# A change to a kernel

A Trainium2 kernel in raw Bass. Each change is traced through the code before it is run; then its result is given, and at the end why.

## The inputs

From the reference program:

~~~python
kernel_name = 'mk_prb_d4_jaxref_r8_68fd24'
~~~

The reference program's inputs, by name, type and shape:

~~~text
L0_attn_x: float32 [1, 1024, 256]
L0_attn_wq: float32 [256, 256]
L0_attn_wk: float32 [256, 256]
L0_attn_wv: float32 [256, 256]
L0_attn_wo: float32 [256, 256]
L0_attn_fq1_w: float32 [16, 16]
L0_attn_fq1_b: float32 [16]
L0_attn_fq2_w: float32 [16, 16]
L0_attn_fq2_b: float32 [16]
L0_attn_fk1_w: float32 [16, 16]
L0_attn_fk1_b: float32 [16]
L0_attn_fk2_w: float32 [16, 16]
L0_attn_fk2_b: float32 [16]
L0_attn_norm_w: float32 [16]
L0_ffn_gate_cp: float32 [2033]
L0_ffn_up_cp: float32 [2033]
L0_ffn_down_cp: float32 [2033]
L1_attn_wq: float32 [256, 2048]
L1_attn_wk: float32 [256, 2048]
L1_attn_wv: float32 [256, 2048]
L1_attn_wo: float32 [2048, 256]
L1_ffn_gate_w: float32 [256, 7]
L1_ffn_expert_bias: float32 [7]
L1_ffn_shared_w1: float32 [1, 256, 256]
L1_ffn_shared_w2: float32 [1, 128, 256]
L1_ffn_routed_w1: float32 [7, 256, 256]
L1_ffn_routed_w2: float32 [7, 128, 256]
L2_attn_Wi: float32 [256, 256]
L2_attn_Wf: float32 [256, 256]
L2_attn_Wg: float32 [256, 256]
L2_attn_Wo: float32 [256, 256]
L2_attn_g_norm_weight: float32 [256]
L2_ffn_weight: float32 [256, 256]
L2_ffn_bias: float32 [256]
L3_attn_W_in: float32 [256, 256]
L3_attn_b_in: float32 [256]
L3_attn_W_gx: float32 [8, 32, 16]
L3_attn_b_gx: float32 [8, 16]
L3_attn_W_ga: float32 [8, 32, 16]
L3_attn_b_ga: float32 [8, 16]
L3_attn_a_real: float32 [128]
L3_attn_a_imag: float32 [128]
L3_attn_W_out: float32 [256, 256]
L3_attn_b_out: float32 [256]
L3_ffn_w_gate_up: float32 [2048, 256]
L3_ffn_w_proj: float32 [256, 1024]
~~~

## The kernel

This version passes the check below. Parts that the changes do not touch are left out, as marked.

~~~python
import numpy as np
from contextlib import ExitStack
import concourse.bass as bass
from concourse import mybir
F32 = mybir.dt.float32
F32R = mybir.dt.float32r
BF16 = mybir.dt.bfloat16
U8 = mybir.dt.uint8
I32 = mybir.dt.int32
ALU = mybir.AluOpType
ACT = mybir.ActivationFunctionType
AX = mybir.AxisListType
P = 128
T, D = 1024, 256
NT = T // P
KD = D // P
BW = 512
NB = T // BW
TPB = BW // P
# ... lines 20 to 32 left out
ER = 7
E1 = ER + 1
CAP = T // ER
ROUNDS, REST = CAP // 8, CAP % 8
assert ROUNDS % 2 == 0 and REST and ROUNDS // 2 < H1
PAD = -4.0
TAKEN = -2.0
# ... lines 40 to 66 left out
def build(nc, dram, out):
    ctx = ExitStack()
    with ctx:
        def sb(name, cols, dt=F32, parts=P):
            return ctx.enter_context(nc.sbuf_tensor(name, [parts, cols], dt))
        def sem(name):
            return ctx.enter_context(nc.semaphore(name))
# ... lines 74 to 80 left out
        stats = sb("stats", NT * 6)[:, :].rearrange("p (t s) -> p t s", t=NT)
        mv = sb("mv", NT * 2)[:, :].rearrange("p (t s) -> p t s", t=NT)
        lnw = sb("lnw", NT)[:, :]
        minus_half = sb("minus_half", TPB)[:, :]
# ... lines 85 to 91 left out
        arena = sb("arena", ARENA)
        zone = sb("zone", ZONE)
        ps = [ctx.enter_context(nc.psum_tensor(f"bank{b}", [P, BW], F32))[:, :] for b in range(8)]
# ... lines 95 to 110 left out
        bank_full = [sem(f"bank{b}_full") for b in range(8)]
        uses, counts, left_by, turn = [0] * 8, {}, [None] * 8, [0]
        class Group:
            pass
        def group(ready, bank=None):
            g, b = Group(), turn[0] % 8 if bank is None else bank
            turn[0] += bank is None
            uses[b] += 1
            counts[ready] = counts.get(ready, 0) + 1
            g.ps, g.full_sem, g.full = ps[b], bank_full[b], (bank_full[b], uses[b])
            g.ready_sem, g.ready, g.free = ready, (ready, counts[ready]), left_by[b]
# ... lines 122 to 127 left out
        def step(ins, done):
            ins.then_inc(done, 1)
            counts[done] = counts.get(done, 0) + 1
            return counts[done]
        x_loaded, const_loaded, spline_loaded, mask_loaded = (
            sem("x_loaded"), sem("const_loaded"), sem("spline_loaded"), sem("mask_loaded"))
        lA_loaded, lB_loaded, lD_loaded, rows_loaded, raw_loaded = (
            sem("lA_loaded"), sem("lB_loaded"), sem("lD_loaded"), sem("rows_loaded"), sem("raw_loaded"))
        dve_done, act_done, pool_done = sem("dve_done"), sem("act_done"), sem("pool_done")
        ln_var, ln_inv, xn_ready, xT_ready, x_added = (
            sem("ln_var"), sem("ln_inv"), sem("xn_ready"), sem("xT_ready"), sem("x_added"))
        spl_x, spl_first, spl_done = sem("spl_x"), sem("spl_first"), sem("spl_done")
        raw0_ready, v0_ready, f2_ready, f1_ready = (
            sem("raw0_ready"), sem("v0_ready"), sem("f2_ready"), sem("f1_ready"))
        kpar_ready, ktok_ready, st_ready, kv_read, kvbd_ready = (
            sem("kpar_ready"), sem("ktok_ready"), sem("st_ready"), sem("kv_read"), sem("kvbd_ready"))
        silu_ready, hid_ready, osq_ready, oms_ready, ostd_ready, on_ready, oT_ready = (
            sem("silu_ready"), sem("hid_ready"), sem("osq_ready"), sem("oms_ready"), sem("ostd_ready"),
            sem("on_ready"), sem("oT_ready"))
        w16_cast, tern_sum, tern_signs, tern_ready, wT3_ready = (
            sem("w16_cast"), sem("tern_sum"), sem("tern_signs"), sem("tern_ready"), sem("wT3_ready"))
        cs_loaded, wqk_loaded, wv_loaded, wo_loaded = (
            sem("cs_loaded"), sem("wqk_loaded"), sem("wv_loaded"), sem("wo_loaded"))
        aff_ready, score_ready, wsel_ready, wcol_ready, topk = (
            sem("aff_ready"), sem("score_ready"), sem("wsel_ready"), sem("wcol_ready"), sem("topk"))
        rope_half, qk_ready, v1_ready, smax_ready, exp_done, rinv_ready, prob_ready, pT_ready, oT1_ready = (
            sem("rope_half"), sem("qk_ready"), sem("v1_ready"), sem("smax_ready"), sem("exp_done"),
            sem("rinv_ready"), sem("prob_ready"), sem("pT_ready"), sem("oT1_ready"))
        w1e_loaded, w2e_loaded = [sem("w1e_loaded0"), sem("w1e_loaded1")], [sem("w2e_loaded0"), sem("w2e_loaded1")]
        esilu_ready, ehid_ready = sem("esilu_ready"), sem("ehid_ready")
        id16_ready, ln3_ready, b2q_ready, beats_clear = (
            sem("id16_ready"), sem("ln3_ready"), sem("b2q_ready"), sem("beats_clear"))
        bw_ready, bwT_ready, gate2_ready, scan_in, scan_sq, ms2_ready, std2_ready, z2_ready = (
            sem("bw_ready"), sem("bwT_ready"), sem("gate2_ready"), sem("scan_in"), sem("scan_sq"),
            sem("ms2_ready"), sem("std2_ready"), sem("z2_ready"))
        xh_ready, gate3_ready, cplx, cplx_act, col3, h3_ready, hsq_ready, ms3_ready, std3_ready, rst_loaded = (
            sem("xh_ready"), sem("gate3_ready"), sem("cplx"), sem("cplx_act"), sem("col3"), sem("h3_ready"),
            sem("hsq_ready"), sem("ms3_ready"), sem("std3_ready"), sem("rst_loaded"))
# ... lines 166 to 172 stand in the diff
            sem("xT_hi"), sem("wqk_hi"), sem("wqk_split"), sem("wo_hi"), sem("wo_split"), sem("raw_kept"), sem("oT1_hi"))
        w1e_hi, w1e_split = [sem("w1e_hi0"), sem("w1e_hi1")], [sem("w1e_split0"), sem("w1e_split1")]
        w2e_hi, w2e_split = [sem("w2e_hi0"), sem("w2e_hi1")], [sem("w2e_split0"), sem("w2e_split1")]
        eprod_ready, ehid_hi = sem("eprod_ready"), sem("ehid_hi")
        out_done = sem("out_done")
        m = Carve(arena0)
        lA = m.cols(A_END + A_END % 2)
        hid0_at = m.at
        win, phase = m.cols(SPB), m.cols(SPB)
        hid0 = Carve(arena0, hid0_at).grid(NI, T)
        m.at = hid0_at + NI * T
        f2s_at = m.at
        basis = m.cols(6 * P)
# ... lines 186 to 234 left out
        sT, sT0, wT1 = m.cols(T + 8)[0:ER, :], m.cols(T)[0:ER, :], m.cols(T)[0:ER, :]
        top8 = m.cols(8)[0:ER, :]
        wcol = m.grid(E1, NT)
# ... lines 238 to 245 left out
        xn2 = m.grid(NT, D)
# ... lines 247 to 253 left out
        c3 = [m.cols(T) for _ in range(15)]
# ... lines 255 to 279 left out
        g_down0 = groups(x_added, NT // 2)
        g_oT0 = groups(oT_ready, NB, KD)
        g_wo0 = groups(x_added, NT // 2)
# ... lines 283 to 285 left out
        g_sT = [group(topk, 6 + b) for b in range(NB)]
        HEAD0 = dict(uses=list(uses), added=counts[x_added], left=list(left_by))
        PER_HEAD = [3, 3, 2, 2, 2, 2, 3, 3]
        for b in range(8):
            uses[b] += PER_HEAD[b] * H1
        counts[x_added] += 4 * H1
        WSEL = dict(uses=uses[0])
        uses[0] += 1
        EXP0 = dict(uses=list(uses), added=counts[x_added])
        for b in range(8):
            uses[b] += 2 * (E1 // 2)
        counts[x_added] += E1 * 4
        left_by = [(x_added, counts[x_added])] * 8
# ... lines 299 to 302 left out
        g_ffn2 = groups(x_added, NT // 2)
        g_wT3 = groups(wT3_ready, TERN // (8 * P))
        g_ms2 = group(ms2_ready)
        g_wo2 = groups(x_added, NT // 2)
# ... lines 307 to 311 left out
        g_down3 = [group(x_added, b) for b in SUMS]
        g_ms3 = group(ms3_ready)
        g_out3 = groups(x_added, NT // 2)
        block = ctx.enter_context(nc.Block())
        @block.sync
        def _(sp):
# ... lines 318 to 326 left out
            sp.wait_ge(x_added, HEAD0["added"])
# ... lines 328 to 335 left out
            with sp.Fori(0, H1 - 1) as h:
                sp.wait_ge(wqk_split, h + 1)
                sp.dma_start(wqk, dram["qk"][h + 1]).then_inc(wqk_loaded, 16)
                sp.wait_ge(bank_full[1], h * 3 + (HEAD0["uses"][1] + 3))
# ... lines 340 to 342 left out
            with sp.Fori(0, E1 // 2 - 1) as i:
# ... lines 344 to 349 left out
            sp.wait_ge(*g_wo2[-1].ready)
# ... lines 351 to 356 left out
        def _(pe):
# ... lines 358 to 360 left out
            def turn_xn(layer, xn):
                for b in range(NB):
                    for k in range(KD):
                        g = g_xT[layer][b][k]
                        reuse(g)
                        for tt in range(TPB):
                            t = b * TPB + tt
# ... lines 368 to 467 left out
            for b in range(NB):
                for k in range(KD):
# ... lines 470 to 472 left out
                    for tt in range(TPB):
                        last = pe.transpose(g.ps[:, tok(tt)], o0[:, b * TPB + tt, tok(k)], ident)
                    last.then_inc(g.full_sem, 1)
            for p in range(NT // 2):
                pe.wait_ge(oT_ready, KD * (2 * p // TPB + 1))
                tall(g_wo0[p], p, lambda t: [(oT0[:, k, tok(t)], lA[:, A_O + k * D:A_O + (k + 1) * D]) for k in range(KD)])
# ... lines 479 to 488 left out
            def project_qk(h, j):
# ... lines 490 to 496 left out
                split_product(ps[j % 2], [(cut(parts(wqk2), ALL, tok(mm * KD + k)), cut(parts(xT1), ALL, k, slice(b * BW, (b + 1) * BW)))
                                          for k in range(KD)]).then_inc(bank_full[j % 2], 1)
            def project_v(h, j):
# ... lines 500 to 502 left out
                for tt in range(TPB):
                    for k in range(KD):
                        last = pe.matmul(ps[j][:, tok(tt)], xT[:, k, tok(j * TPB + tt)], wv1[:, k, :], start=(k == 0), stop=(k == KD - 1))
                last.then_inc(bank_full[j], 1)
            def scores(h):
                for g in range(4):
# ... lines 509 to 516 left out
                    last.then_inc(bank_full[2 + g % 2], 1)
            def turn_probs(h, g):
# ... lines 519 to 526 left out
                last.then_inc(bank_full[4 + g % 2], 1)
            def weigh_values(h, g):
                pe.wait_ge(pT_ready, h * 4 + (g + 1))
                if g % 2 == 0:
                    pe.wait_ge(x_added, h * 4 + (HEAD0["added"] - 1 + g // 2))
                if g == 0:
                    pe.wait_ge(v1_ready, h * 2 + 2)
                for tt in range(2):
                    t = 2 * g + tt
                    if t:
                        pe.matmul(ps[6 + g // 2][:, tok(t % TPB)], v1[:, t - 1, :], pT1[:, t, 0, :], start=True, stop=False)
                    last = pe.matmul(ps[6 + g // 2][:, tok(t % TPB)], v1[:, t, :], pT1[:, t, 1, :], start=(t == 0), stop=True)
                if g % 2:
                    last.then_inc(bank_full[6 + g // 2], 1)
            def project_out(h, p):
# ... lines 542 to 546 left out
                if p >= 2:
                    pe.wait_ge(x_added, h * 4 + (HEAD0["added"] + p - 1))
                for tt in range(2):
                    last = split_product(ps[6 + p % 2][:, tt * D:(tt + 1) * D], [(cut(parts(oT1), ALL, tok(2 * p + tt)), parts(wo2p))])
                last.then_inc(bank_full[6 + p % 2], 1)
            def head(h, more):
                scores(h)
                if more:
# ... lines 555 to 558 left out
                if more:
# ... lines 560 to 562 left out
                if more:
# ... lines 564 to 568 left out
                if more:
# ... lines 570 to 572 left out
                if more:
# ... lines 574 to 589 left out
            for b in range(NB):
                g = g_sT[b]
                reuse(g)
                for tt in range(TPB):
                    last = pe.transpose(g.ps[0:ER, tok(tt)], score[:, b * TPB + tt, :], ident)
# ... lines 595 to 597 left out
            with pe.Fori(0, H1 - 1) as h:
                head(h, True)
            head(H1 - 1, False)
            pe.wait_ge(wsel_ready, 1)
            pe.wait_ge(x_added, EXP0["added"])
            for t in range(NT):
                last = pe.transpose(ps[0][:, t * ER:(t + 1) * ER], wT1[:, tok(t)], ident[0:ER, 0:ER])
            last.then_inc(bank_full[0], 1)
            pe.wait_ge(wcol_ready, 1)
            with pe.Fori(0, E1 // 2) as i:
                for a in range(2):
                    pe.wait_ge(w1e_split[a], i + 1)
                    for j in range(4):
                        b, n = divmod(j, 2)
                        pe.wait_ge(x_added, i * 8 + (EXP0["added"] + 4 * a + j - 7))
                        split_product(ps[4 * a + j], [(cut(parts(w1e2[a]), ALL, tok(k * KD + n)), cut(parts(xT1), ALL, k, slice(b * BW, (b + 1) * BW)))
                                                      for k in range(KD)]).then_inc(bank_full[4 * a + j], 1)
                for a in range(2):
                    pe.wait_ge(w2e_split[a], i + 1)
                    for j in range(4):
# ... lines 618 to 620 left out
                        last.then_inc(bank_full[4 * a + j], 1)
            turn_xn(2, xn2)
# ... lines 623 to 662 left out
            for p in range(NT // 2):
                tall(g_wo2[p], p, lambda t: [(z2[:, k, tok(t)], lB[:, B_W + 3 * KD * D + k * D:B_W + 3 * KD * D + (k + 1) * D]) for k in range(KD)])
# ... lines 665 to 717 left out
            pe.wait_ge(h3_ready, 1)
# ... lines 719 to 722 left out
        def _(act):
# ... lines 724 to 753 left out
            for mm in range(4):
                for b in range(NB):
# ... lines 756 to 760 left out
                    if mm < KD:
                        act.activation(f2s[:, n % 2, :], g.ps, ACT.Identity, scale=DK0 ** -0.5, bias=small[:, 8:9]).then_inc(g.ready_sem, 1)
# ... lines 763 to 771 left out
            k = step(act.activation(small[:, 1:2], small[:, 0:1], ACT.Exp, scale=-1.0), act_done)
            act.wait_ge(act_done, k)
            act.activation(small[:, 2:3], small[:, 1:2], ACT.Ln, bias=ones[:, 0:1]).then_inc(ln3_ready, 1)
# ... lines 775 to 789 left out
            act.activation(oss[:, 1, :], oss[:, 0, :], ACT.Sqrt).then_inc(ostd_ready, 1)
            for b in range(NB):
                for k in range(KD):
                    g = g_oT0[b][k]
                    act.wait_ge(*g.full)
                    act.activation(oT0[:, k, b * BW:(b + 1) * BW], g.ps, ACT.Copy, scale=lA[:, A_COL + 4:A_COL + 5]).then_inc(g.ready_sem, 1)
# ... lines 796 to 801 left out
            def keep_v(h):
                for j in range(2):
                    act.wait_ge(bank_full[j], h * 3 + (HEAD0["uses"][j] + 3))
                    act.activation(v1[:, j * TPB:(j + 1) * TPB, :], ps[j].rearrange("p (t d) -> p t d", t=TPB), ACT.Copy).then_inc(v1_ready, 1)
            def keep_pT(h, g):
                act.wait_ge(bank_full[4 + g % 2], h * 2 + (HEAD0["uses"][4 + g % 2] + g // 2 + 1))
# ... lines 808 to 812 left out
            def keep_oT(h, b):
                act.wait_ge(bank_full[6 + b], h * 3 + (HEAD0["uses"][6 + b] + 1))
                act.activation(oT1[0][:, b * BW:(b + 1) * BW].bitcast(F32R), ps[6 + b], ACT.Copy).then_inc(oT1_hi, 1)
            def keep_raw(h, j):
                act.wait_ge(bank_full[j % 2], h * 3 + (HEAD0["uses"][j % 2] + j // 2 + 1))
# ... lines 818 to 820 left out
            def round_wqk(h):
                act.wait_ge(wqk_loaded, h * 16 + 16)
                if not isinstance(h, int) or h:
                    act.wait_ge(bank_full[1], h * 3 + (HEAD0["uses"][1] - 1))
                act.activation(wqk2[0].bitcast(F32R), wqk, ACT.Copy).then_inc(wqk_hi, 1)
            def round_wo(h):
                act.wait_ge(wo_loaded, h * 16 + 16)
                act.wait_ge(bank_full[7], h * 3 + HEAD0["uses"][7])
                act.activation(wo2p[0].bitcast(F32R), wo1, ACT.Copy).then_inc(wo_hi, 1)
            def head(h, more):
                if more:
                    round_wqk(h + 1)
                for g in range(4):
                    act.wait_ge(smax_ready, h * 4 + (g + 1))
                    for t in (2 * g, 2 * g + 1):
                        lo = P if t == 0 else 0
                        last = act.activation(S1[:, t, lo:], S1[:, t, lo:], ACT.Exp, scale=-1.0, bias=nmax[:, t:t + 1], accum_out=rsum[:, t:t + 1])
                    last.then_inc(exp_done, 1)
                    if more and g >= 2:
# ... lines 840 to 843 left out
                if more:
                    keep_raw(h + 1, 2)
                keep_pT(h, 2)
                if more:
# ... lines 848 to 851 left out
                if more:
# ... lines 853 to 860 left out
            with act.Fori(0, H1 - 1) as h:
                head(h, True)
            head(H1 - 1, False)
            with act.Fori(0, E1 // 2) as i:
                for a in range(2):
                    act.wait_ge(w1e_loaded[a], i * 16 + 16)
                    act.wait_ge(bank_full[4 * a + 3], i * 2 + EXP0["uses"][4 * a + 3])
# ... lines 868 to 871 left out
                for a in range(2):
                    for b in range(NB):
                        act.wait_ge(bank_full[4 * a + 2 * b + 1], i * 2 + (EXP0["uses"][4 * a + 2 * b + 1] + 1))
# ... lines 875 to 880 left out
            for n in range(3):
                for half in range(KD):
                    for b in range(NB):
# ... lines 884 to 886 left out
                        if n == 0:
                            act.activation(fa[:, half, at], g.ps, ACT.Sigmoid)
                            act.activation(fneg[:, half, at], g.ps, ACT.Sigmoid, scale=-1.0).then_inc(g.ready_sem, 1)
# ... lines 890 to 901 left out
            act.activation(ms2[:, 1, :], ms2[:, 0, :], ACT.Sqrt).then_inc(std2_ready, 1)
# ... lines 903 to 919 left out
            act.activation(c3[4], c3[3], ACT.Exp, scale=small[:, 4:5])
            act.activation(c3[5], c3[3], ACT.Exp, scale=small[:, 5:6]).then_inc(cplx_act, 1)
# ... lines 922 to 941 left out
            act.activation(c3[10], c3[8], ACT.Sin, scale=TWO_PI)
            k = step(act.activation(c3[9], c3[8], ACT.Abs), act_done)
            act.wait_ge(act_done, k)
            act.activation(c3[11], c3[9], ACT.Sin, scale=-TWO_PI, bias=small[:, 7:8]).then_inc(cplx_act, 1)
# ... lines 946 to 948 left out
            act.activation(c3[13], c3[7], ACT.Sin, scale=TWO_PI)
            k = step(act.activation(c3[12], c3[7], ACT.Abs), act_done)
            act.wait_ge(act_done, k)
            act.activation(c3[14], c3[12], ACT.Sin, scale=-TWO_PI, bias=small[:, 7:8]).then_inc(cplx_act, 1)
            keep_hidden(1)
            silu_of(2)
            act.wait_ge(cplx, 3)
            act.activation(c3[10], c3[9], ACT.Square, bias=ones[:, 0:1])
            act.activation(c3[11], c3[8], ACT.Square).then_inc(cplx_act, 1)
            keep_hidden(2)
            silu_of(3)
            act.wait_ge(cplx, 4)
            act.activation(c3[10], c3[10], ACT.Sqrt, bias=small[:, 9:10]).then_inc(cplx_act, 1)
# ... lines 962 to 968 stand in the diff
                keep_hidden(q)
            act.wait_ge(*g_ms3.ready)
            act.activation(ms3[:, 1, :], ms3[:, 0, :], ACT.Sqrt).then_inc(std3_ready, 1)
        @block.vector
        def _(dve):
            def chain(ins):
# ... lines 975 to 992 stand in the diff
                dve.tensor_tensor(x[:, 2 * p:2 * p + 2, :], x[:, 2 * p:2 * p + 2, :],
                                  g.ps.rearrange("p (t d) -> p t d", t=2), ALU.add).then_inc(g.ready_sem, 1)
            def x_is(value):
                dve.wait_ge(x_added, value)
            dve.wait_ge(spline_loaded, 48)
            for c in range(SPB // BW):
                at = slice(c * BW, (c + 1) * BW)
                dve.tensor_tensor(win[0:3 * SPR, at], win[0:3 * SPR, at], phase[0:3 * SPR, at], ALU.mult).then_inc(spl_x, 1)
            def second_cubics(w):
                for c in range(SPB // BW):
                    g = g_spl[w][c][1]
                    dve.wait_ge(*g.full)
                    dve.wait_ge(*g_spl[w][c][0].ready)
                    dve.copy_predicated(V[w][:, c * BW:(c + 1) * BW], smask[:, w // 2, c * BW:(c + 1) * BW], g.ps).then_inc(g.ready_sem, 1)
# ... lines 1007 to 1014 stand in the diff
            dve.tensor_scalar(small[:, 8:9], lA[:, A_COL + 1:A_COL + 2], DK0 ** -0.5, None, ALU.mult).then_inc(b2q_ready, 1)
            dve.wait_ge(w16_cast, 6)
            chain(dve.tensor_reduce(tern_s[:, 0:TG], w16.rearrange("p (g e) -> p g e", e=GRP), AX.X, ALU.add, apply_absolute_value=True))
            chain(dve.tensor_scalar(tern_s16, tern_s[:, 0:TG], 1.0 / GRP, None, ALU.mult))
            chain(dve.tensor_scalar(tern_s[:, TG:2 * TG], tern_s16, BF16_1E8, None, ALU.max))
            step(dve.tensor_scalar(tern_s[:, 2 * TG:3 * TG], tern_s[:, TG:2 * TG], 0.5 + 2.0 ** -9, None, ALU.mult), dve_done)
            dve.tensor_scalar(tern_s[:, 3 * TG:4 * TG], tern_s[:, TG:2 * TG], -0.5 - 2.0 ** -9, None, ALU.mult).then_inc(tern_sum, 1)
            dve.wait_ge(tern_sum, 1)
            for mm in range(4):
                for b in range(NB):
                    n = mm * NB + b
                    g2, g = g_f[mm][b]
                    dve.wait_ge(*g.full)
# ... lines 1028 to 1030 left out
                    dve.scalar_tensor_tensor(out=dst, in0=g.ps, scalar=lA[:, bias:bias + 1], in1=f2s[:, n % 2, :],
                                             op0=ALU.add, op1=ALU.mult).then_inc(g.ready_sem, 1)
# ... lines 1033 to 1041 left out
            k1 = step(dve.tensor_scalar(small[:, 3:4], lD[:, D_COL + 4:D_COL + 5], 0.0, None, ALU.max), dve_done)
            k2 = step(dve.tensor_scalar(small[:, 6:7], lD[:, D_COL + 5:D_COL + 6], float(1 / (2 * np.pi)), None, ALU.mult), dve_done)
            areal = lD[:, D_COL + 4:D_COL + 5]
            dve.scalar_tensor_tensor(out=small[:, 0:1], in0=areal, scalar=-1.0, in1=areal, op0=ALU.mult, op1=ALU.max).then_inc(col3, 1)
            def sums_of_squares(c):
                dve.wait_ge(*g_o0[c].ready)
                dve.tensor_reduce(oss[:, 0, c * H0:(c + 1) * H0], osq[:, c % 2, :].rearrange("p (h e) -> p h e", e=DK0),
                                  AX.X, ALU.add).then_inc(oms_ready, 1)
            for c in range(NT):
# ... lines 1051 to 1068 left out
                if c < NT - 1:
# ... lines 1070 to 1075 left out
                    dve.tensor_tensor(kvbd[:, c + 1, :], kvbd[:, c, :], kvtmp, ALU.add).then_inc(kvbd_ready, 1)
            sums_of_squares(NT - 1)
            dve.wait_ge(ln3_ready, 1)
            after(k2)
            chain(dve.tensor_tensor(small[:, 3:4], small[:, 3:4], small[:, 2:3], ALU.add))
            step(dve.tensor_scalar(small[:, 4:5], small[:, 3:4], -8.0, None, ALU.mult), dve_done)
            dve.tensor_scalar(small[:, 5:6], small[:, 3:4], -16.0, None, ALU.mult).then_inc(col3, 1)
            dve.wait_ge(oms_ready, NT)
            dve.tensor_scalar(oss[:, 0, :], oss[:, 0, :], 1.0 / DK0, EPS, ALU.mult, ALU.add).then_inc(oms_ready, 1)
            dve.wait_ge(ostd_ready, 1)
            chain(dve.reciprocal(oss[:, 2, :], oss[:, 1, :]))
            for b in range(NB):
                ob = o0[:, b * TPB:(b + 1) * TPB, :].rearrange("p t (h e) -> p (t h) e", e=DK0)
                rb = oss[:, 2, b * TPB * H0:(b + 1) * TPB * H0]
                dve.tensor_tensor(ob, ob, rb.unsqueeze(2).to_broadcast([P, TPB * H0, DK0]), ALU.mult).then_inc(on_ready, 1)
            for p in range(NT // 2):
                add_pair(g_down0[p], p)
# ... lines 1093 to 1100 stand in the diff
                g, at = g_xT[1][b][k], slice(b * BW, (b + 1) * BW)
                dve.wait_ge(xT_hi, n + 1)
                dve.wait_ge(xT1_kept, n + 1)
                dve.tensor_tensor(xT1[1][:, k, at].bitcast(F32R), g.ps, xT1[0][:, k, at], ALU.subtract).then_inc(g.ready_sem, 1)
            def hold():
                dve.sem_inc(held, 1)
            def take_eight(r):
                dve.wait_ge(topk, r * 2 + NB)
                hold()
                dve.max(top8, sT[:, 0:T]).then_inc(topk, 1)
                dve.wait_ge(topk, r * 2 + (NB + 1))
                hold()
                dve.match_replace(sT[:, 0:T], top8, sT[:, 0:T], TAKEN).then_inc(topk, 1)
            def rotate(h, j):
# ... lines 1115 to 1121 left out
            def row_max(h, g):
                dve.wait_ge(bank_full[2 + g % 2], h * 2 + (HEAD0["uses"][2 + g % 2] + g // 2 + 1))
                hold()
                for tt in range(2):
                    t = 2 * g + tt
                    lo = P if t == 0 else 0
                    last = dve.tensor_tensor_reduce(S1[:, t, lo:], ps[2 + g % 2][:, tt * 2 * P + lo:(tt + 1) * 2 * P], winmask[:, lo:],
                                                    -SC1, 3.0e38, ALU.add, ALU.min, nmax[:, t:t + 1])
                last.then_inc(smax_ready, 1)
            def rest_of_oT(h, b):
                dve.wait_ge(oT1_hi, h * 2 + (b + 1))
                at = slice(b * BW, (b + 1) * BW)
                dve.tensor_tensor(oT1[1][:, at].bitcast(F32R), ps[6 + b], oT1[0][:, at], ALU.subtract).then_inc(oT1_ready, 1)
            def add_head(h, p):
                dve.wait_ge(bank_full[6 + p % 2], h * 3 + (HEAD0["uses"][6 + p % 2] + 2 + p // 2))
                dve.wait_ge(x_added, h * 4 + (HEAD0["added"] + p - 3))
                for tt in range(2):
                    t = 2 * p + tt
# ... lines 1140 to 1148 stand in the diff
                if choose:
                    take_eight(h * 2)
                if more:
                    rotate(h + 1, 2)
                    rotate(h + 1, 3)
                dve.wait_ge(exp_done, h * 4 + 4)
                dve.reciprocal(rinv, rsum).then_inc(rinv_ready, 1)
                for b in range(NB):
                    rest_of_oT(h, b)
                if choose:
                    take_eight(h * 2 + 1)
                dve.wait_ge(rinv_ready, h + 1)
                for p in range(4):
# ... lines 1162 to 1170 left out
            for o in range(ER):
                if o:
                    k = step(dve.tensor_tensor(beats[:, o, :, 0:o], aff[:, :, o:o + 1].to_broadcast([P, NT, o]), aff[:, :, 0:o], ALU.is_gt), dve_done)
                if o < ER - 1:
                    k = step(dve.tensor_tensor(beats[:, o, :, o + 1:], aff[:, :, o:o + 1].to_broadcast([P, NT, ER - 1 - o]), aff[:, :, o + 1:], ALU.is_ge), dve_done)
            after(k)
            chain(dve.tensor_reduce(rank, beats.rearrange("p o t e -> p t e o"), AX.X, ALU.add))
            chain(dve.tensor_scalar(picked, rank, 2.0, None, ALU.is_lt))
            step(dve.tensor_tensor(score, aff, picked, ALU.mult), dve_done)
            chain(dve.tensor_scalar(rank, picked, 1.0, None, ALU.subtract))
            dve.tensor_tensor(score, score, rank, ALU.add).then_inc(score_ready, 1)
            dve.memset(sT[:, T:], PAD)
            for b in range(NB):
                g = g_sT[b]
                dve.wait_ge(*g.full)
                at = slice(b * BW, (b + 1) * BW)
                chain(dve.tensor_copy(sT0[:, at], g.ps[0:ER, :]))
# ... lines 1188 to 1199 stand in the diff
            chain(dve.memset(wcol, 1.0))
# ... lines 1201 to 1207 stand in the diff
                        dve.wait_ge(esilu_ready, i * 4 + (2 * a + b + 1))
                        dve.tensor_tensor(ehid[:, a, b * BW:(b + 1) * BW], ps[4 * a + 2 * b], esilu[:, a, b * BW:(b + 1) * BW], ALU.mult).then_inc(eprod_ready, 1)
                    for b in range(NB):
# ... lines 1211 to 1228 stand in the diff
            chain(dve.tensor_scalar(bwt, bw, 0.0, 2.0, ALU.is_ge, ALU.mult))
            for o in range(KD):
                k = step(dve.tensor_scalar(bwt[:, o, :], bwt[:, o, :], -1.0, bw_alpha[:, o:o + 1], ALU.add, ALU.mult), dve_done)
            after(k)
            chain(dve.tensor_tensor(bwt, bwt, bw, ALU.subtract))
            dve.tensor_tensor(bw, bwt, bw, ALU.add).then_inc(bw_ready, 1)
            for half in range(KD):
                dve.wait_ge(*g_gate2[1][half][NB - 1].ready)
                chain(dve.tensor_tensor(isil[:, half, :], isil[:, half, :], fneg[:, half, :], ALU.mult))
                chain(dve.tensor_tensor_scan(o2[:, half, :], fa[:, half, :], isil[:, half, :], 0.0, ALU.mult, ALU.add))
                dve.tensor_tensor(osq2[:, half, :], o2[:, half, :], o2[:, half, :], ALU.mult).then_inc(scan_sq, 1)
            for p in range(NT // 2):
                x_is(g_ffn2[p].ready[1] - 1)
# ... lines 1242 to 1244 left out
                dve.scalar_tensor_tensor(out=z2[:, half, :], in0=o2[:, half, :], scalar=lB[:, B_GW + half:B_GW + half + 1], in1=gsil[:, half, :],
                                         op0=ALU.mult, op1=ALU.mult).then_inc(z2_ready, 1)
            dve.wait_ge(*g_ms2.full)
            dve.tensor_scalar(ms2[:, 0, :], g_ms2.ps[:, 0:NT], 1.0 / D, EPS, ALU.mult, ALU.add).then_inc(g_ms2.ready_sem, 1)
            dve.wait_ge(std2_ready, 1)
            chain(dve.reciprocal(ms2[:, 2, :], ms2[:, 1, :]))
            def add_scaled(g, p, scale):
                dve.wait_ge(*g.full)
                for tt in range(2):
                    t = 2 * p + tt
                    last = dve.scalar_tensor_tensor(out=x[:, t, :], in0=g.ps[:, tt * D:(tt + 1) * D], scalar=scale[:, t:t + 1], in1=x[:, t, :],
                                                    op0=ALU.mult, op1=ALU.add)
                last.then_inc(g.ready_sem, 1)
# ... lines 1258 to 1265 stand in the diff
                    n = q * NB + b
                    g1, g = g_gu3[q][b]
                    dve.wait_ge(*g.full)
                    dve.wait_ge(*g1.ready)
                    if n >= 4:
                        dve.wait_ge(hid3_split, n - 3)
                    dve.tensor_tensor(hid3[:, n % 4, :], g.ps, silu3[:, n % 2, :], ALU.mult).then_inc(g.ready_sem, 1)
            def whole(dst, src):
                return dve.tensor_scalar(dst, src, ROUND, ROUND, ALU.add, ALU.subtract)
            for n in range(NB * KD):
                b, k = divmod(n, KD)
                g, at = g_xT[3][b][k], slice(b * BW, (b + 1) * BW)
                dve.wait_ge(xT_hi, NB * KD + n + 1)
                dve.tensor_tensor(xT3[1][:, k, at].bitcast(F32R), g.ps, xT3[0][:, k, at], ALU.subtract).then_inc(g.ready_sem, 1)
            xr, xi, gx, ga, mag, msq, tau, theta = c3[0:8]
# ... lines 1281 to 1284 left out
            step(dve.tensor_tensor_scan(theta, rst3, tau, 0.0, ALU.mult, ALU.add), dve_done)
            chain(whole(c3[8], tau))
            dve.tensor_tensor(c3[8], tau, c3[8], ALU.subtract).then_inc(cplx, 1)
            chain(whole(turns[:, 0, :], chunks[:, :, CH - 1]))
            chain(dve.tensor_tensor(turns[:, 1, :], chunks[:, :, CH - 1], turns[:, 0, :], ALU.subtract))
            chain(dve.tensor_tensor_scan(turns[:, 2, :], ones[:, 0:NCH], turns[:, 1, :], 0.0, ALU.mult, ALU.add))
            chain(dve.tensor_tensor(turns[:, 3, :], turns[:, 2, :], turns[:, 1, :], ALU.subtract))
            chain(whole(turns[:, 4, :], turns[:, 3, :]))
            chain(dve.tensor_tensor(turns[:, 3, :], turns[:, 3, :], turns[:, 4, :], ALU.subtract))
            hidden(0)
            chain(dve.tensor_tensor(chunks, chunks, turns[:, 3, :].unsqueeze(2).to_broadcast([P, NCH, CH]), ALU.add))
            chain(whole(c3[12], theta))
            dve.tensor_tensor(theta, theta, c3[12], ALU.subtract).then_inc(cplx, 1)
            hidden(1)
            dve.wait_ge(cplx_act, 2)
            chain(dve.tensor_tensor(c3[8], msq, c3[10], ALU.mult))
            chain(dve.tensor_tensor(c3[9], c3[8], c3[10], ALU.mult))
            step(dve.scalar_tensor_tensor(out=c3[9], in0=c3[9], scalar=2.0, in1=msq, op0=ALU.mult, op1=ALU.subtract), dve_done)
            dve.scalar_tensor_tensor(out=c3[8], in0=c3[8], scalar=-2.0, in1=c3[11], op0=ALU.mult, op1=ALU.mult).then_inc(cplx, 1)
            hidden(2)
            dve.wait_ge(cplx_act, 4)
            dve.tensor_tensor(c3[10], c3[10], c3[11], ALU.add).then_inc(cplx, 1)
            hidden(3)
            dve.wait_ge(cplx_act, 5)
# ... lines 1309 to 1345 stand in the diff
            chain(dve.reciprocal(ms3[:, 2, :], ms3[:, 1, :]))
            for p in range(NT // 2):
                x_is(g_down3[p].ready[1] - 1)
                add_scaled(g_down3[p], p, ms3[:, 2, :])
            for p in range(NT // 2):
                x_is(g_out3[p].ready[1] - 1)
                add_pair(g_out3[p], p)
        @block.gpsimd
        def _(pool):
            def chain(ins):
                pool.wait_ge(pool_done, step(ins, pool_done))
            def inverse_deviations(layer):
                for b in range(NB):
                    pool.wait_ge(ln_var, NB * layer + b + 1)
                    pool.tensor_tensor(lnw[:, b * TPB:(b + 1) * TPB], lnw[:, b * TPB:(b + 1) * TPB], minus_half, ALU.pow).then_inc(ln_inv, 1)
# ... lines 1361 to 1363 left out
            for n in range(6):
                w, (t0, t1) = tern_part(n), [by_group(t) for t in tern_t]
                pool.wait_ge(tern_signs, n + 1)
                chain(pool.tensor_tensor(t0, t0, t1, ALU.subtract))
                chain(pool.tensor_tensor(t0, t0, tern_group(1, n), ALU.mult))
                chain(pool.tensor_tensor(t0, t0, w, ALU.subtract))
                pool.tensor_tensor(w, w, t0, ALU.add).then_inc(tern_ready, 1)
                pool.wait_ge(tern_ready, n + 1)
            def rest(pair, whole):
                return pool.tensor_tensor(pair[1].bitcast(F32R), whole, pair[0], ALU.subtract)
            def turn_qk(h, js):
                for j in js:
# ... lines 1376 to 1380 left out
                    pool.tensor_tensor((kT1, qT1)[j % 2][:, at], qraw[:, j, :], qsin[:, j, :], ALU.add).then_inc(qk_ready, 1)
# ... lines 1382 to 1391 left out
            with pool.Fori(0, H1 - 1) as h:
# ... lines 1393 to 1397 left out
            with pool.Fori(0, E1 // 2) as i:
# ... lines 1399 to 1404 left out
            inverse_deviations(2)
            pool.memset(hacc, 0.0).then_inc(hsq_ready, 1)
            pool.wait_ge(win3_hi, 1)
            rest(win3, lD[:, D_IN:D_IN + KD * D]).then_inc(win3_split, 1)
            inverse_deviations(3)
            for n in range(NI * NB):
                q, b = divmod(n, NB)
                at = slice(b * BW, (b + 1) * BW)
                pool.wait_ge(hid3_hi, n + 1)
                pool.tensor_tensor(hid3p[1][:, q % 3, at].bitcast(F32R), hid3[:, n % 4, :], hid3p[0][:, q % 3, at], ALU.subtract).then_inc(hid3_split, 1)
                if n in (2 * NB - 1, 3 * NB - 1):
                    half = q - 1
                    pool.wait_ge(*g_gate3[1][NB - 1].ready)
# ... lines 1418 to 1423 stand in the diff
def spline_plan():
    n = I0 * D
    t = np.linspace(0.0, N_CTRL - 1.0, n, dtype=np.float64)
    seg = np.clip(np.floor(t).astype(np.int64), 0, N_CTRL - 2).reshape(SPB, P)
    first = seg[:, 0]
    past = (seg - first[:, None]).T
    assert past.min() == 0 and past.max() == 1
    points = np.clip(first[None, :] - 1 + np.arange(WIN)[:, None], 0, N_CTRL - 1)
    phi = t.reshape(SPB, P)[:, 0] - first
    delta = (N_CTRL - 1.0) / (n - 1)
    cubic = 0.5 * np.array([[0, -1, 2, -1], [2, 0, -5, 3], [0, 1, 4, -3], [0, 0, -1, 1]], np.float64)
    choose = [[1, 0, 0, 0], [1, 1, 0, 0], [1, 2, 1, 0], [1, 3, 3, 1]]
    basis = np.zeros((3 * SPR, 3, 2, P))
# ... lines 1437 to 1444 left out
def kernel(**inputs):
# ... lines 1446 to 1499 left out
    arrays = {
# ... lines 1501 to 1506 left out
        "w1": w1.reshape(E1, KD, P, D).transpose(0, 2, 1, 3), "w2": w2, "tern": tern,
# ... lines 1508 to 1516 left out
~~~

## The check

Each version is built for the chip and then run in the instruction-level simulator with its race detector on. The run must end, and the outputs must be finite and agree with the reference within bounds. A version can fail by a data race, a semaphore race, a deadlock, NaN or inf, wrong values, a read of memory that it has not written, or a refusal by the build. The simulator fills memory that was never written with NaN and refuses most reads of bytes that still belong to an earlier tile.

## Change 1, to the kernel above

~~~diff
--- before.py
+++ after.py
@@ -166,7 +166,8 @@
         held = sem("held")
         win3_hi, win3_split, hid3_hi, hid3_split, hid3_used = (
             sem("win3_hi"), sem("win3_split"), sem("hid3_hi"), sem("hid3_split"), sem("hid3_used"))
-        gated = sem("gated")
+        gated, root_ready, xcr_ready, xci_ready, hre_ready, turned_ready, back_ready = (
+            sem("gated"), sem("root_ready"), sem("xcr_ready"), sem("xci_ready"), sem("hre_ready"), sem("turned_ready"), sem("back_ready"))
         affT_ready = sem("affT_ready")
         xT1_kept, cos_done = sem("xT1_kept"), sem("cos_done")
         xT_hi, wqk_hi, wqk_split, wo_hi, wo_split, raw_kept, oT1_hi = (
@@ -962,7 +963,10 @@
             keep_hidden(3)
             silu_of(4)
             act.wait_ge(cplx, 5)
-            act.activation(c3[11], c3[10], ACT.Sqrt, scale=0.5).then_inc(cplx_act, 1)
+            act.activation(c3[11], c3[10], ACT.Sqrt, scale=0.5)
+            k = step(act.activation(c3[3], c3[10], ACT.Ln, scale=2.0), act_done)
+            act.wait_ge(act_done, k)
+            act.activation(c3[3], c3[3], ACT.Exp, scale=-0.5).then_inc(cplx_act, 1)
             keep_hidden(4)
             for q in range(5, NI):
                 silu_of(q)
@@ -975,18 +979,18 @@
                 dve.wait_ge(dve_done, step(ins, dve_done))
             def after(k):
                 dve.wait_ge(dve_done, k)
+            def measure(tiles):
+                for t in tiles:
+                    step(dve.bn_stats(stats[:, t, :], x[:, t, :]), dve_done)
             def normalise(layer, xn, b):
-                tiles = range(b * TPB, (b + 1) * TPB)
-                for t in tiles:
-                    k = step(dve.bn_stats(stats[:, t, :], x[:, t, :]), dve_done)
-                after(k)
-                for t in tiles:
+                after(counts[dve_done])
+                for t in range(b * TPB, (b + 1) * TPB):
                     k = step(dve.bn_aggr(mv[:, t, :], stats[:, t, :]), dve_done)
                 after(k)
                 inv = slice(b * TPB, (b + 1) * TPB)
                 dve.tensor_scalar(lnw[:, inv], mv[:, inv, 1], EPS, None, ALU.add).then_inc(ln_var, 1)
                 dve.wait_ge(ln_inv, NB * layer + b + 2)
-                for t in tiles:
+                for t in range(b * TPB, (b + 1) * TPB):
                     dve.tensor_scalar(xn[:, t, :], x[:, t, :], mv[:, t, 0:1], lnw[:, t:t + 1], ALU.subtract, ALU.mult).then_inc(xn_ready, 1)
             def add_pair(g, p):
                 dve.wait_ge(*g.full)
@@ -1007,8 +1011,10 @@
             dve.wait_ge(mask_loaded, 16)
             second_cubics(0)
             dve.wait_ge(x_loaded, 16)
+            measure(range(TPB))
             normalise(0, xn0, 0)
             second_cubics(1)
+            measure(range(TPB, NT))
             normalise(0, xn0, 1)
             second_cubics(2)
             dve.wait_ge(lA_loaded, 16)
@@ -1093,8 +1099,9 @@
             for p in range(NT // 2):
                 x_is(p + 1)
                 add_pair(g_wo0[p], p)
+                x_is(g_wo0[p].ready[1])
+                measure((2 * p, 2 * p + 1))
                 if p % 2:
-                    x_is(g_wo0[p].ready[1])
                     normalise(1, xn1, p // 2)
             for n in range(NB * KD):
                 b, k = divmod(n, KD)
@@ -1140,9 +1147,18 @@
                     last = dve.scalar_tensor_tensor(out=x[:, t, :], in0=ps[6 + p % 2][:, tt * D:(tt + 1) * D], scalar=rinv[:, t:t + 1],
                                                     in1=x[:, t, :], op0=ALU.mult, op1=ALU.add)
                 last.then_inc(x_added, 1)
+            def weigh_tokens():
+                dve.wait_ge(topk, NB + 2 * ROUNDS)
+                chain(dve.max(top8, sT[:, 0:T]))
+                chain(dve.memset(top8[:, REST:], PAD))
+                step(dve.match_replace(sT, top8, sT, TAKEN), dve_done)
+                chain(dve.tensor_scalar(sT0, sT0, 0.0, None, ALU.max))
+                dve.scalar_tensor_tensor(out=wT1, in0=sT[:, 0:T], scalar=TAKEN, in1=sT0, op0=ALU.is_equal, op1=ALU.mult).then_inc(wsel_ready, 1)
             def head(h, more, choose):
                 for g in range(4):
                     row_max(h, g)
+                if not more:
+                    weigh_tokens()
                 if more:
                     rotate(h + 1, 0)
                     rotate(h + 1, 1)
@@ -1188,12 +1204,6 @@
                 dve.tensor_copy(sT[:, at], g.ps[0:ER, :]).then_inc(topk, 1)
             with dve.Fori(0, ROUNDS // 2) as h:
                 head(h, True, True)
-            dve.wait_ge(topk, NB + 2 * ROUNDS)
-            chain(dve.max(top8, sT[:, 0:T]))
-            chain(dve.memset(top8[:, REST:], PAD))
-            step(dve.match_replace(sT, top8, sT, TAKEN), dve_done)
-            chain(dve.tensor_scalar(sT0, sT0, 0.0, None, ALU.max))
-            dve.scalar_tensor_tensor(out=wT1, in0=sT[:, 0:T], scalar=TAKEN, in1=sT0, op0=ALU.is_equal, op1=ALU.mult).then_inc(wsel_ready, 1)
             with dve.Fori(ROUNDS // 2, H1 - 1) as h:
                 head(h, True, False)
             head(H1 - 1, False, False)
@@ -1201,7 +1211,7 @@
             dve.wait_ge(bank_full[0], WSEL["uses"] + 1)
             dve.tensor_copy(wcol[:, 0:ER, :], ps[0][:, 0:NT * ER].rearrange("p (t e) -> p e t", t=NT)).then_inc(wcol_ready, 1)
             dve.wait_ge(wcol_ready, 1)
-            with dve.Fori(0, E1 // 2) as i:
+            def hidden_pair(i):
                 for a in range(2):
                     for b in range(NB):
                         dve.wait_ge(bank_full[4 * a + 2 * b], i * 2 + (EXP0["uses"][4 * a + 2 * b] + 1))
@@ -1211,18 +1221,28 @@
                         at = slice(b * BW, (b + 1) * BW)
                         dve.wait_ge(ehid_hi, i * 4 + (2 * a + b + 1))
                         dve.tensor_tensor(ehid2[1][:, a, at].bitcast(F32R), ehid[:, a, at], ehid2[0][:, a, at], ALU.subtract).then_inc(ehid_ready, 1)
+            def add_expert(i, a, j):
+                dve.wait_ge(bank_full[4 * a + j], i * 2 + (EXP0["uses"][4 * a + j] + 2))
+                dve.wait_ge(x_added, i * 8 + (EXP0["added"] + 4 * a + j - 3))
+                for tt in range(2):
+                    t = 2 * j + tt
+                    last = dve.scalar_tensor_tensor(out=x[:, t, :], in0=ps[4 * a + j][:, tt * D:(tt + 1) * D], scalar=wcol[:, i * 2 + a, t:t + 1],
+                                                    in1=x[:, t, :], op0=ALU.mult, op1=ALU.add)
+                last.then_inc(x_added, 1)
+            with dve.Fori(0, E1 // 2 - 1) as i:
+                hidden_pair(i)
                 for a in range(2):
                     for j in range(4):
-                        dve.wait_ge(bank_full[4 * a + j], i * 2 + (EXP0["uses"][4 * a + j] + 2))
-                        dve.wait_ge(x_added, i * 8 + (EXP0["added"] + 4 * a + j - 3))
-                        for tt in range(2):
-                            t = 2 * j + tt
-                            last = dve.scalar_tensor_tensor(out=x[:, t, :], in0=ps[4 * a + j][:, tt * D:(tt + 1) * D], scalar=wcol[:, i * 2 + a, t:t + 1],
-                                                            in1=x[:, t, :], op0=ALU.mult, op1=ALU.add)
-                        last.then_inc(x_added, 1)
-            x_is(EXP0["added"] + 4 * E1)
-            for b in range(NB):
-                normalise(2, xn2, b)
+                        add_expert(i, a, j)
+            hidden_pair(E1 // 2 - 1)
+            for j in range(4):
+                add_expert(E1 // 2 - 1, 0, j)
+            for j in range(4):
+                add_expert(E1 // 2 - 1, 1, j)
+                x_is(EXP0["added"] + 4 * E1 - 3 + j)
+                measure((2 * j, 2 * j + 1))
+                if j % 2:
+                    normalise(2, xn2, j // 2)
             dve.wait_ge(lB_loaded, 16)
             chain(dve.tensor_reduce(bw_alpha, bw, AX.X, ALU.add, apply_absolute_value=True))
             step(dve.tensor_scalar(bw_alpha, bw_alpha, 1.0 / D, None, ALU.mult), dve_done)
@@ -1258,8 +1278,9 @@
             for p in range(NT // 2):
                 x_is(g_wo2[p].ready[1] - 1)
                 add_scaled(g_wo2[p], p, ms2[:, 2, :])
+                x_is(g_wo2[p].ready[1])
+                measure((2 * p, 2 * p + 1))
                 if p % 2:
-                    x_is(g_wo2[p].ready[1])
                     normalise(3, xn3, p // 2)
             def hidden(q):
                 for b in range(NB):
@@ -1309,37 +1330,32 @@
             dve.scalar_tensor_tensor(out=c3[10], in0=c3[10], scalar=1.0, in1=c3[9], op0=ALU.add, op1=ALU.add).then_inc(cplx, 1)
             hidden(4)
             dve.wait_ge(cplx_act, 6)
-            chain(dve.tensor_scalar(c3[10], c3[11], 2.0, 1e-30, ALU.mult, ALU.max))
-            chain(dve.reciprocal(c3[10], c3[10]))
-            chain(dve.tensor_tensor(c3[8], c3[8], c3[10], ALU.mult))
-            re, im = c3[11], c3[8]
+            dve.tensor_tensor(c3[8], c3[8], c3[3], ALU.mult).then_inc(root_ready, 1)
+            re, im, xcr, xci, sn, cn, tmp = c3[11], c3[8], c3[9], c3[10], c3[13], c3[14], c3[6]
             dve.wait_ge(gated, 2)
-            step(dve.tensor_tensor(c3[9], re, xr, ALU.mult), dve_done)
-            chain(dve.tensor_tensor(c3[10], im, xi, ALU.mult))
-            k = step(dve.tensor_tensor(c3[9], c3[9], c3[10], ALU.subtract), dve_done)
-            after(k)
-            step(dve.tensor_tensor(c3[10], re, xi, ALU.mult), dve_done)
-            chain(dve.tensor_tensor(c3[5], im, xr, ALU.mult))
-            chain(dve.tensor_tensor(c3[10], c3[10], c3[5], ALU.add))
+            step(dve.tensor_tensor(xcr, re, xr, ALU.mult), dve_done)
+            dve.wait_ge(root_ready, 1)
+            chain(dve.tensor_tensor(tmp, im, xi, ALU.mult))
+            dve.tensor_tensor(xcr, xcr, tmp, ALU.subtract).then_inc(xcr_ready, 1)
             hidden(5)
-            xcr, xci, sn, cn = c3[9], c3[10], c3[13], c3[14]
-            step(dve.tensor_tensor(c3[0], xcr, cn, ALU.mult), dve_done)
-            chain(dve.tensor_tensor(c3[1], xci, sn, ALU.mult))
-            chain(dve.tensor_tensor(c3[0], c3[0], c3[1], ALU.add))
-            step(dve.tensor_tensor(c3[1], xci, cn, ALU.mult), dve_done)
-            chain(dve.tensor_tensor(c3[5], xcr, sn, ALU.mult))
-            chain(dve.tensor_tensor(c3[1], c3[1], c3[5], ALU.subtract))
+            dve.wait_ge(xcr_ready, 1)
+            step(dve.tensor_tensor(c3[12], xcr, cn, ALU.mult), dve_done)
+            dve.wait_ge(xci_ready, 1)
+            chain(dve.tensor_tensor(tmp, xci, sn, ALU.mult))
+            chain(dve.tensor_tensor(c3[0], c3[12], tmp, ALU.add))
+            dve.tensor_tensor_scan(c3[2], mag, c3[0], 0.0, ALU.mult, ALU.add).then_inc(hre_ready, 1)
             hidden(6)
-            step(dve.tensor_tensor_scan(c3[2], mag, c3[0], 0.0, ALU.mult, ALU.add), dve_done)
+            hidden(7)
+            dve.wait_ge(hre_ready, 1)
+            step(dve.tensor_tensor(c3[5], c3[2], cn, ALU.mult), dve_done)
+            dve.wait_ge(turned_ready, 1)
             chain(dve.tensor_tensor_scan(c3[3], mag, c3[1], 0.0, ALU.mult, ALU.add))
-            hidden(7)
-            step(dve.tensor_tensor(c3[5], c3[2], cn, ALU.mult), dve_done)
             chain(dve.tensor_tensor(c3[8], c3[3], sn, ALU.mult))
-            k = step(dve.tensor_tensor(c3[5], c3[5], c3[8], ALU.subtract), dve_done)
-            after(k)
-            step(dve.tensor_tensor(c3[8], c3[2], sn, ALU.mult), dve_done)
-            chain(dve.tensor_tensor(c3[9], c3[3], cn, ALU.mult))
-            dve.tensor_tensor(c3[8], c3[8], c3[9], ALU.add).then_inc(h3_ready, 1)
+            step(dve.tensor_tensor(c3[5], c3[5], c3[8], ALU.subtract), dve_done)
+            dve.tensor_tensor(c3[9], c3[3], cn, ALU.mult).then_inc(back_ready, 1)
+            dve.wait_ge(back_ready, 2)
+            after(counts[dve_done])
+            dve.tensor_tensor(c3[8], c3[9], c3[10], ALU.add).then_inc(h3_ready, 1)
             dve.wait_ge(*g_ms3.full)
             dve.tensor_scalar(ms3[:, 0, :], g_ms3.ps[:, 0:NT], 1.0 / I0, EPS3, ALU.mult, ALU.add).then_inc(g_ms3.ready_sem, 1)
             dve.wait_ge(std3_ready, 1)
@@ -1418,6 +1434,22 @@
                     pool.tensor_tensor(c3[half], c3[half], c3[2], ALU.mult).then_inc(gated, 1)
                 pool.wait_ge(hsq_ready, n + 1)
                 pool.tensor_tensor(hacc[:, at], hacc[:, at], hsq3[:, n % 2, :], ALU.add).then_inc(hsq_ready, 1)
+                if n == 5 * NB - 1:
+                    pool.wait_ge(root_ready, 1)
+                    pool.tensor_tensor(c3[5], c3[8], c3[0], ALU.mult).then_inc(pool_done, 1)
+                    pool.wait_ge(gated, 2)
+                    pool.tensor_tensor(c3[10], c3[11], c3[1], ALU.mult).then_inc(pool_done, 1)
+                    pool.wait_ge(pool_done, counts[pool_done] + 2)
+                    pool.tensor_tensor(c3[10], c3[10], c3[5], ALU.add).then_inc(xci_ready, 1)
+                if n == 6 * NB - 1:
+                    pool.wait_ge(xci_ready, 1)
+                    pool.wait_ge(xcr_ready, 1)
+                    pool.tensor_tensor(c3[1], c3[10], c3[14], ALU.mult).then_inc(pool_done, 1)
+                    pool.tensor_tensor(c3[5], c3[9], c3[13], ALU.mult).then_inc(pool_done, 1)
+                    pool.wait_ge(pool_done, counts[pool_done] + 4)
+                    pool.tensor_tensor(c3[1], c3[1], c3[5], ALU.subtract).then_inc(turned_ready, 1)
+            pool.wait_ge(hre_ready, 1)
+            pool.tensor_tensor(c3[10], c3[2], c3[13], ALU.mult).then_inc(back_ready, 1)
 def halves(w):
     k, n = w.shape
     return w.reshape(k // P, P, n).transpose(1, 0, 2).reshape(P, -1)
~~~

### Trace

1. Hunks in order.
   - Six new semaphores.
   - ACT: Ln and Exp now produce (2·c3[10])^-0.5 in c3[3].
   - DVE: `measure` is split out of `normalise`, at layers 0, 1, 2 and 3.
   - `weigh_tokens` moves into the last `head`.
   - The expert loop loses its last trip to unrolled code, with `normalise(2, ...)` interleaved.
   - The complex tail changes from DVE only to DVE plus Pool, on c3[0..14].
   - Pool: new blocks at n = 9 and n = 11 and one instruction after the loop.

2. Semaphore count. The printed semaphores, the eight bank ones included, come to about 123, and six more give about 129. That is below the 256 on the core (the Trainium skill's overview), of which some are reserved, so this likely closes.

3. ACT root. Does `cplx_act` 6 cover c3[11], whose Sqrt lost its increment? Sqrt, Ln and Exp sit on one queue that the Trainium skill (PSUM page) calls strict FIFO, and the Exp that increments follows a wait on the Ln behind the Sqrt. Ln to Exp in place is covered by `act.wait_ge(act_done, k)`. c3[3] (`ga`) was last read, in the printed lines, by the two Exp activations on ACT much earlier. Values: the old factor is 1/(2·sqrt(c/2)) = (2c)^-0.5, so the algebra matches. The 1e-30 guard is gone, but c is a square root plus 1 + c3[9], with c3[9] = msq·(2s²−1) and s the sine, so c stays positive while msq is below one. This closes.

4. `measure` and `normalise`. Layer 0: four `bn_stats` steps, then `after(counts[dve_done])` waits on the latest. Layer 1: `x_is(g_wo0[p].ready[1])` follows each pair's add, so x tiles 2p and 2p+1 are complete when read. Layer 3 has the same shape. This closes.

5. Expert tail. The last trip is i = 3. `add_expert(3, 1, j)` brings `x_added` to EXP0 + 24 + 4 + j + 1 = EXP0 + 29 + j. The wait is EXP0 + 32 − 3 + j, the same number, for j = 0 and j = 3 alike. `normalise(2, xn2, 0)` now writes xn2 while PE may still run a = 1, j = 2 and 3. Whether xn2 shares arena columns with expert buffers is in left-out Carve lines, so nothing is concluded. The Pool side, `inverse_deviations(2)`, comes after its Fori, which needs from DVE only work that is already issued, so no cycle appears.

6. `weigh_tokens`. It waits on `topk` at NB + 2·ROUNDS, which the choosing heads reach before the second Fori. It now runs in `head(H1 - 1, False, False)`, outside any Fori, so its `chain` counts hold. PE waits on `wsel_ready` only after its last head. This closes.

7. Pool n = 9 (5·NB − 1, NB = 2). It waits on `root_ready`, writes c3[5] = c3[8]·c3[0], waits on `gated` 2, writes c3[10] = c3[11]·c3[1], waits on two `pool_done` increments and adds. Is c3[0] ordered before the first read? It was gated at n = 3, and the n = 4 trip waits on `hsq_ready` 5, raised by an add issued after the gate. c3[10] and msq in c3[5] were last used before `root_ready`. DVE uses c3[6] (tau) as its temporary, whose printed uses are over. This closes.

8. Pool n = 11 (6·NB − 1). It waits on `xci_ready` and `xcr_ready`, writes c3[1] = c3[10]·c3[14] and c3[5] = c3[9]·c3[13], waits on `pool_done` + 4, subtracts c3[5] from c3[1] and raises `turned_ready`. DVE's read of c3[1] ended before `xcr_ready`. c3[13] and c3[14] precede `cplx_act` 6. The uncounted increments total 2, then 4, which matches.

9. DVE against those writes. c3[0] and c3[8] are rewritten after `xci_ready`, which closes Pool's reads of them at n = 9. c3[9] is rewritten after `turned_ready`, which closes that one. c3[5] is the remaining name:
   `dve.wait_ge(hre_ready, 1)`
   `step(dve.tensor_tensor(c3[5], c3[2], cn, ALU.mult), dve_done)`
   `dve.wait_ge(turned_ready, 1)`
   The write to c3[5] stands before the wait. `hre_ready` is DVE's own increment and says nothing of Pool at n = 11. Does something earlier order Pool's write and read of c3[5] first?

10. Candidates. `hidden(7)` covers n = 14 and 15 and waits `hid3_split` at n − 3 = 11 and 12. Value 12 is raised by Pool's subtraction in trip n = 11, which is issued before the new block of that trip. The `hsq_ready` add of that trip is also before the block. `xci_ready`, awaited by DVE, belongs to n = 9. ACT's `silu_of(7)` follows `keep_hidden(6)` (n = 12, 13); with two hsq3 slots the need is for Pool's add at n = 11 at most, again before the block. PE's full signal for q = 7 would close it only if PE finished a product needing `hid3_split` 13 or more first; the PE lines are left out. On printed lines no edge runs from the Pool c3[5] accesses to the DVE write.

11. Effect. If DVE reaches the write while Pool is between its multiply and subtract, c3[1] or the real part is wrong; in any case two engines write the same bytes unordered. Elementwise SBUF work on both engines has no implicit order, as the Trainium skill's overview states that engines run in parallel and synchronise only by semaphores.

12. Rest of the tail. Pool's final c3[10] write waits on `hre_ready`, after DVE's read of xci. `back_ready` has two producers, and the wait is for their total of 2. Deadlock: `turned_ready` needs only `hidden(5)` and n = 11, which run before; this closes.

13. Forecast. The unordered c3[5] accesses by DVE and Pool are the strongest finding, resting only on PE order being unable to close them; the xn2 overlap stays unknown. A data race is the expected first failure.

Verdict before the run: it fails with a data race (chance of passing: 32 in 100).

### Result

The version failed with a data race.

~~~text
RaceCondition: Single-core race (core 0)
WRITE(arena) without proper synchronization with prior op READ(arena) which is Pool instruction #248, but this WRITE is only synchronized with Pool instructions through #245.
Prior Instruction I-4291 :  PL TensorTensor wait:S[pool_done]>=22 out=[dt.float32@arena_set+3072:[[22000, 128], [1, 1024]]] in=[dt.float32@arena_set+3072:[[22000, 128], [1, 1024]], dt.float32@arena_set+7168:[[22000, 128], [1, 1024]]] op=AluOpType.subtract  update:S[turned_ready]++1
Current Instruction I-4020 : DVE TensorTensor wait:S[hre_ready]>=1 out=[dt.float32@arena_set+7168:[[22000, 128], [1, 1024]]] in=[dt.float32@arena_set+4096:[[22000, 128], [1, 1024]], dt.float32@arena_set+16384:[[22000, 128], [1, 1024]]] op=AluOpType.mult  update:S[dve_done]++1
~~~

## Trying a fix

Step 9 of the trace found this fault. The message's WRITE, I-4020, is DVE's `c3[5]` multiply under `hre_ready`; the READ, I-4291, is Pool's subtract at n = 11, Pool instruction #248, which raises `turned_ready`. DVE was synchronized only through #245, so that wait must precede the write.

~~~diff
--- before.py
+++ after.py
@@ -1348,6 +1348,6 @@
             hidden(7)
             dve.wait_ge(hre_ready, 1)
+            dve.wait_ge(turned_ready, 1)
             step(dve.tensor_tensor(c3[5], c3[2], cn, ALU.mult), dve_done)
-            dve.wait_ge(turned_ready, 1)
             chain(dve.tensor_tensor_scan(c3[3], mag, c3[1], 0.0, ALU.mult, ALU.add))
             chain(dve.tensor_tensor(c3[8], c3[3], sn, ALU.mult))
~~~

The wait now orders Pool's multiply into `c3[5]` and its subtract before DVE's write. No count changes. Pool raises `turned_ready` without needing anything DVE issues after the wait, so no cycle appears. Pool's last write to `c3[10]` follows DVE's read through `hre_ready`, and the final add waits for both `back_ready` increments. The remaining risk is a value error from the Ln and Exp root, or a later fault in left-out readers. Chance of passing: 88 in 100.

The patched version passed the check.

The pass confirms that the earlier wait on `turned_ready` removes the reported race and that the outputs computed with the new root agree within the bounds; the patched version was not run on a chip. The patch gives up the possible overlap of DVE's `c3[5]` multiply with Pool's block at n = 11. A separate scratch name for Pool's product would also avoid the conflict, but the left-out lines would have to show that one is free.

## Why change 1 failed

Deciding rule: accesses by two engines to the same bytes, at least one of them a write, need a semaphore path. The race detector enforces it, and the overview named in step 11 says engines synchronise only through semaphores.

Before the change, c3[5] as scratch in this tail belonged to DVE alone, ordered by `chain`.

On a chip the same order is missing: Pool could subtract DVE's product, or overwrite it. Whether timing would expose it is not run.

The trace in hindsight. Steps 9 and 10 decided it and hold.

The PE doubt in step 10 rested on left-out lines; the message settles that no path covers the subtract. The xn2 doubt in step 5 also rested on left-out Carve lines; the patched version keeps those lines and passes, which settles it for the check.

To carry over. When part of a one-engine chain moves to a second engine, check each scratch name both engines use: the other engine's last access must be ordered before the next write, by a wait there or by an earlier path. A wait one line after the write is too late.
